# A change to a kernel

A Trainium2 kernel in raw Bass. Each change is traced through the code before it is run; then its result is given, and at the end why.

## The inputs

From the reference program:

~~~python
kernel_name = 'mk_gnn_ffn_d1_gnn_r8_4ca9d3'
~~~

The reference program's inputs, by name, type and shape:

~~~text
x: float32 [6250, 256]
src: int32 [206250]
dst: int32 [206250]
edge_type_16: int32 [206250]
L0_gnn_Wf: float32 [16, 256, 256]
L0_gnn_Wb: float32 [16, 256, 256]
L0_gnn_loop_weight: float32 [256, 256]
L0_gnn_forward_bias: float32 [256]
L0_gnn_backward_bias: float32 [256]
L0_gnn_self_bias: float32 [256]
L0_ffn_attention_mask: float32 [8, 1, 1, 512]
L0_ffn_wr: float32 [256, 1]
L0_ffn_br: float32 [1]
L0_ffn_w1: float32 [256, 1024]
L0_ffn_b1: float32 [1024]
L0_ffn_w2: float32 [1024, 256]
L0_ffn_b2: float32 [256]
~~~

## The kernel

This version passes the check below. Parts that the changes do not touch are left out, as marked.

~~~python
from contextlib import ExitStack
import numpy as np
import concourse.bass as bass
from concourse import mybir
F32 = mybir.dt.float32
BF16 = mybir.dt.bfloat16
I32 = mybir.dt.int32
ALU = mybir.AluOpType
ACT = mybir.ActivationFunctionType
AX = mybir.AxisListType
P = 128
TOP = 0x40000000
# ... lines 13 to 21 left out
def gnn_ffn_kernel(nc, x, src, dst, etype, wf, wb, loop_w, fwd_bias, bwd_bias, self_bias,
                   wr, br, w1, b1, w2, b2, table_f, table_b, x_self, out):
    N, D = x.shape
    E = src.shape[0]
    R = wf.shape[0]
    H = w1.shape[1]
    NB = -(-N // P)
    LAST = N - (NB - 1) * P
    KC = D // P
    HC = H // P
    PAD_ROW = N * R
    EP = 125
    EC = E // EP
    PADS = P - 1
    PASSES = NB
    KEYS = 107 * 16
    K_TOP = max(1, N // 2) - 1
    assert EP * EC == E and EC + PADS <= LANE and N <= 1 << 13 and D == 256
    assert NB % 7 == 0 and NB % 4 == 1
    assert PASSES * TILES * P >= E + NB * PADS and KEYS >= (PASSES + 1) * TILES
    SENTINEL = TOP | (NB << 24) | PAD_ROW
    PB = R * D // 512
    PARTS = 21
    ROW_STAGES = LANE_BITS * (LANE_BITS + 1) // 2 + 1
    ROW_PASSES = 10
    MERGE_PASSES = 4
    SPLIT = ROW_PASSES + 7 * MERGE_PASSES
    RING = 22
    SELF_AT = 6
# ... lines 51 to 56 stand in the diff
            return ctx.enter_context(nc.sbuf_tensor(name, shape, dt))
        def pb(name, shape, dt=F32):
            return ctx.enter_context(nc.psum_tensor(name, shape, dt))
        def sem(name):
            return ctx.enter_context(nc.semaphore(name))
        h_mem = sb("h_mem", [P, NB * D])
        h = h_mem[:, :].rearrange("p (b d) -> p b d", d=D)
        acc_mem = sb("acc_mem", [P, NB * (D + 1)])
        acc = acc_mem[:, :].rearrange("p (b c) -> p b c", c=D + 1)
        skeys = acc_mem[:, 0:2 * LANE].rearrange("p (a f) -> p a f", a=2)
        skeys_i = skeys.bitcast(I32)
        HELD_AT = NB - 3 * LANE // D
        held = h_mem[:, HELD_AT * D:NB * D].rearrange("p (a f) -> p a f", a=3)
        assert RING % 2 == 0 and SPLIT % 2 == 0 and RING + 2 <= HELD_AT <= SPLIT + 2
        work = [acc_mem[:, (2 + a) * LANE:(3 + a) * LANE] for a in range(2)]
        work_i = [w.bitcast(I32) for w in work]
        typ_i = acc_mem[:, 4 * LANE:4 * LANE + EC].bitcast(I32)
        xt2 = acc_mem[:, 0:NB * KC * P].rearrange("p (b c n) -> p b c n", b=NB, c=KC)
        w_mem = sb("w_mem", [P, KC * R * D])
        wrel = w_mem[:, :].rearrange("p (c r o) -> p c r o", c=KC, r=R)
        w1_sb = w_mem[:, 0:KC * H].rearrange("p (c m) -> p c m", c=KC)
        w2_sb = w_mem[:, KC * H:KC * H + HC * D].rearrange("p (c o) -> p c o", c=HC)
        g_mem = sb("g_mem", [P, HALF * (D + 1)])
        grow = g_mem[:, :].rearrange("p (s c) -> p s c", c=D + 1)
        hot_hi = g_mem[:, 0:HIST * 8].bitcast(BF16).rearrange("p (a c v) -> p a c v", a=2, v=8)
        oh_mem = sb("oh_mem", [P, 2 * HALF * P])
        onehot = oh_mem[:, :].rearrange("p (a s n) -> p a s n", a=2, s=HALF)
        hot_lo = oh_mem[:, 0:HIST * 8].bitcast(BF16).rearrange("p (a c v) -> p a c v", a=2, v=8)
        hid = oh_mem[:, 0:HC * 512].rearrange("p (c n) -> p c n", c=HC)
        stage = sb("stage", [P, 2, R * D // 2])
        keys = sb("keys", [P, PASSES * TILES + KEYS], I32)
        ends_i = [keys[:, a * EC:(a + 1) * EC] for a in range(2)]
        loop_sb = sb("loop_sb", [P, KC, D])
        ident = sb("ident", [P, P])
        iota_f = sb("iota_f", [P, P])
        xh = sb("xh", [P, 2, D])
        xts = sb("xts", [P, 2, KC, P])
        bias_bc = sb("bias_bc", [P, 4, D])
        first_at = [4 * LANE + EC]
        def first(size):
            first_at[0] += size
            return acc_mem[:, first_at[0] - size:first_at[0]]
# ... lines 99 to 106 left out
        sgn3 = sb("sgn3", [P, 3, 8])
        small_i = sb("small_i", [P, 16], I32)
        sgn = sb("sgn", [P, 8])
        sgn2 = sb("sgn2", [P, 8])
        padn = sb("padn", [P, 4])
        stats = stage[:, 1, 0:NB * 6].rearrange("p (b c) -> p b c", c=6)
        mv = sb("mv", [P, NB, 2])
        mneg = sb("mneg", [P, NB])
        rstd = sb("rstd", [P, NB])
        lt = sb("lt", [P, NB])
        rows_i = sb("rows_i", [P, 2, HALF + 3], I32)
        loc_i = sb("loc_i", [P, 2, HALF + 3], I32)
        loc_f = sb("loc_f", [P, 2, HALF + 3])
        pad_f = sb("pad_f", [P, 2, HALF + 3])
        blk_i = sb("blk_i", [1, 2, HALF + 3], I32)
        late_at = [0]
        def late(*shape):
            size = int(np.prod(shape))
            at = g_mem[:, late_at[0]:late_at[0] + size]
# ... lines 126 to 132 stand in the diff
        cmp_f = stage[:, 0, 0:WAYS * NB].rearrange("p (w b) -> p w b", w=WAYS)
        cnt_f = late(2, WAYS)
        steps_f = late(WAYS + 1)
        thr = sb("thr", [P, 4])
        tie = late(4, NB)
        wr_sb = sb("wr_sb", [P, KC])
        b1_sb = sb("b1_sb", [P, HC])
# ... lines 140 to 146 stand in the diff
        ring = bank[0:4]
        pj = bank[4:6]
        ps_t = bank[6]
        ps_s = bank[7]
        names = ("x_in edges_in bias_in wf_in wb_in loop_in ffn_in const_ready dve_chain stats_ready "
# ... lines 152 to 158 stand in the diff
        stage_free = [sem("stage_free_lo"), sem("stage_free_hi")]
        gathered = [sem(f"gathered{n}") for n in range(HALF)]
        out_done = [sem("out_done0"), sem("out_done1")]
        block = ctx.enter_context(nc.Block())
        @block.sync
        def _(sp):
            for a in range(2):
                sp.sem_inc(stage_free[a], 1)
            sp.sem_inc(S["ring_in"], 16)
# ... lines 168 to 172 left out
            for c in range(KC):
                sp.dma_start(wrel[:, c], wf[:, c * P:(c + 1) * P, :].rearrange("r p o -> p r o")).then_inc(S["wf_in"], 16)
            sp.dma_start(typ_i[0:EP, :], etype.rearrange("(p c) -> p c", c=EC)).then_inc(S["edges_in"], 16)
            for c in range(KC):
                sp.dma_start(loop_sb[:, c], loop_w[c * P:(c + 1) * P, :]).then_inc(S["loop_in"], 16)
                sp.dma_start(wr_sb[:, c:c + 1], wr[c * P:(c + 1) * P, :]).then_inc(S["bias_in"], 16)
            for n, b in enumerate((fwd_bias, bwd_bias, self_bias, b2)):
                sp.dma_start(bias_bc[:, n, :], b.rearrange("(a d) -> a d", a=1).broadcast_to([P, D])).then_inc(S["bias_in"], 16)
            sp.dma_start(b1_sb[:, :], b1.rearrange("(c p) -> p c", p=P), allow_slow_non_contiguous=True).then_inc(S["bias_in"], 16)
            sp.dma_start(br_sb[:, :], br.rearrange("(a d) -> a d", a=1).broadcast_to([P, 1])).then_inc(S["bias_in"], 16)
            def turn_ring(i, slot, following):
                at = h[:, RING + slot, :]
                sp.wait_ge(S["h_ready"], 2 * i + 3)
                sp.dma_start(x_self[bass.ds(i * P, P), :], at).then_inc(S["ring_out"], 16)
                if following:
                    sp.wait_ge(S["ring_out"], (i - RING + 1) * 16)
                    sp.dma_start(at, x[bass.ds((i + 2) * P, P), :]).then_inc(S["ring_in"], 16)
            def restore(start, stop):
                sp.dma_start(h[:, start:stop, :], x_self[start * P:stop * P, :].rearrange("(b p) d -> p b d", p=P)).then_inc(S["restored"], 16)
            def store_block(table, i, n, between=None):
                t = table.rearrange("(b p r) d -> b p (r d)", p=P, r=R)
                for a in range(2):
                    sp.wait_ge(S["proj_out"], n * PB + (a + 1) * (PB // 2) + 2)
                    sp.dma_start(t[bass.ds(i, 1), :, a * (R * D // 2):(a + 1) * (R * D // 2)].rearrange("a p f -> (a p) f"),
                                 stage[:, a, :]).then_inc(stored[a], 16)
                    sp.wait_ge(stored[a], (n + 1) * 16)
                    sp.sem_inc(stage_free[a], 1)
                    if a == 0 and between is not None:
                        between()
            with sp.Fori(0, NB) as i:
                store_block(table_f, i, i)
            sp.wait_ge(S["proj_done"], NB * PB)
            for c in range(KC):
                sp.dma_start(wrel[:, c], wb[:, c * P:(c + 1) * P, :].rearrange("r p o -> p r o")).then_inc(S["wb_in"], 16)
            with sp.Fori(0, RING) as i:
                store_block(table_b, i, i + NB)
            with sp.Fori(RING // 2, SPLIT // 2) as j:
# ... lines 210 to 217 left out
            sp.wait_ge(S["ring_out"], (SPLIT + 2 - RING) * 16)
            restore(RING, RING + 2)
            restore(SPLIT, SPLIT + 2)
            with sp.Fori(SPLIT + 2, NB) as i:
# ... lines 222 to 225 left out
            with sp.Fori(0, (NB - 1) // 2) as i:
                for a in range(2):
                    sp.wait_ge(S["fin_ready"], 2 * i + a + 2)
                    sp.dma_start(out[bass.ds(i * 2 * P + a * P, P), :], h[:, bass.ds(2 * i + a, 1), :].rearrange("p a d -> p (a d)")).then_inc(out_done[a], 16)
            sp.wait_ge(S["fin_ready"], NB + 1)
# ... lines 231 to 234 left out
        def _(pool):
# ... lines 236 to 249 left out
            g.memset(grow[:, :, D:D + 1], 1.0).then_inc(S["pool_const"], 1)
            def gather(table, i):
                for t in range(TILES):
# ... lines 253 to 256 left out
                    pool.sem_inc(S["gather_go"], 1)
                    g.indirect_dma_start(grow[:, s, 0:D], None, table,
                                         bass.IndirectOffsetOnAxis(rows_i[:, half, s:s + 1], 0)).then_inc(gathered[s], 16)
# ... lines 260 to 262 left out
            with pool.Fori(0, PASSES) as i:
# ... lines 264 to 266 left out
            with pool.Fori(PASSES, 2 * PASSES) as i:
                gather(table_b, i)
            pool.wait_ge(S["mm_done"], 2 * PASSES * TILES + HALF)
            g.memset(ones[:, :], 1.0).then_inc(S["pool_const"], 1)
            pool.wait_ge(S["pool_const"], 12)
            g.affine_select(out=tri[:, :], in_=ones[:, :], compare_op=ALU.is_gt, fill=0.0,
                            base=0, pattern=[[1, P]], channel_multiplier=-1).then_inc(S["pool_const"], 1)
        @block.scalar
        def _(act):
            a_ = nc.scalar
# ... lines 277 to 282 stand in the diff
                a_.activation(xh[:, 0, :], h[:, bass.ds(i if at is None else at, 1), :].rearrange("p a d -> p (a d)"), ACT.Identity,
                              bias=mneg[:, bass.ds(i, 1)]).then_inc(S["xh_part"], 1)
                act.wait_ge(S["xh_part"], n + 1)
                a_.activation(xh[:, 1, :], xh[:, 0, :], ACT.Copy, scale=rstd[:, bass.ds(i, 1)]).then_inc(S["xh_ready"], 1)
            def copy_turned(n, odd):
                act.wait_ge(S["turned"], n + 2)
                a_.activation(xts[:, odd, :, :].rearrange("p c n -> p (c n)"), ps_t[:, odd * KC * P:(odd + 1) * KC * P],
                              ACT.Copy).then_inc(S["xt_ready"], 1)
            def one_hots(i, half):
                act.wait_ge(S["half_ready"], 2 * i + half + 1)
                for s in range(HALF):
                    a_.activation(onehot[:, half, s, :], iota_f[:, :], ACT.Abs, bias=loc_f[:, half, s:s + 1]).then_inc(S["hot_parts"], 1)
                act.wait_ge(S["hot_parts"], (2 * i + half + 1) * HALF)
                both = onehot[:, half, :, :].rearrange("p s n -> p (s n)")
                a_.activation(both, both, ACT.Relu, scale=-1.0, bias=1.0).then_inc(S["onehots_ready"], 1)
            def project_out(n, following, odd, i=None, at=None):
                if following is not None:
                    norm_block(following, n + 1, at)
                for k in range(PB):
                    half, at = k // (PB // 2), k % (PB // 2) * 512
                    if k == TURN_AT and following is not None:
                        copy_turned(n + 1, 1 - odd)
# ... lines 305 to 307 left out
                    a_.activation(stage[:, half, at:at + 512], pj[k % 2][:, :], ACT.Copy).then_inc(S["proj_out"], 1)
                    if i is not None and k == 4:
                        one_hots(i + 1, 0)
                if i is not None:
                    one_hots(i + 1, 1)
            def project_pairs(start, stop, base):
                with act.Fori(start // 2, stop // 2) as j:
                    for a in range(2):
                        project_out(2 * j + a + base, 2 * j + a + 1, (a + base) % 2, 2 * j + a if base else None)
            norm_block(0, 0)
            copy_turned(0, 0)
# ... lines 319 to 323 left out
            def project_ring(i, a):
                act.wait_ge(S["ring_in"], (i + 1 - RING) * 16)
                project_out(i + NB, i + 1, (a + NB) % 2, i, RING + 1 - a)
            with act.Fori(RING // 2, SPLIT // 2) as j:
                for a in range(2):
                    project_ring(2 * j + a, a)
            project_ring(SPLIT, 0)
            act.wait_ge(S["x_in"], 64)
# ... lines 332 to 364 stand in the diff
            act.wait_ge(S["y_done"], NB - 1)
            hidden(NB // 4, P)
        @block.vector
        def _(dve):
            v = nc.vector
            links = [0]
            for name in ("h_ready", "fin_ready"):
                dve.sem_inc(S[name], 1)
            def link(*ins):
                for x_ in ins:
                    links[0] += 1
                    x_.then_inc(S["dve_chain"], 1)
                dve.wait_ge(S["dve_chain"], links[0])
            dve.wait_ge(S["pool_const"], 10)
            link(v.memset(skeys[:, :, :], bits_as_float(SENTINEL)),
                 v.tensor_copy(iota_f[:, :], iota_i[:, :]))
# ... lines 381 to 383 left out
            def step(*ins):
                for x_ in ins:
                    local[0] += 1
                    x_.then_inc(S["loop_chain"], 1)
                dve.wait_ge(S["loop_chain"], local[0])
            def end_steps():
                local[0] = 0
                dve.sem_clear(S["loop_chain"])
            def finish_statistics(mean, var, neg, inv_std, t):
                step(v.tensor_scalar(neg, mean, -1.0, None, ALU.mult),
                     v.tensor_scalar(var, var, 1.0, EPS, ALU.mult, ALU.add))
                step(v.tensor_scalar(t.bitcast(I32), var.bitcast(I32), 1, None, ALU.logical_shift_right))
                step(v.tensor_scalar(inv_std.bitcast(I32), t.bitcast(I32), -1.0, float(0x5F3759DF), ALU.mult, ALU.add))
                for _ in range(3):
                    step(v.tensor_tensor(t, inv_std, inv_std, ALU.mult))
                    step(v.tensor_tensor(t, t, var, ALU.mult))
                    step(v.tensor_scalar(t, t, -0.5, 1.5, ALU.mult, ALU.add))
                    step(v.tensor_tensor(inv_std, inv_std, t, ALU.mult))
# ... lines 402 to 404 left out
            link(v.tensor_copy(inv[:, :], mv[:, :, 1]))
            finish_statistics(mv[:, :, 0], inv[:, :], mneg[:, :], rstd[:, :], lt[:, :])
            end_steps()
            v.tensor_copy(padn[:, 3:4], iota_f[:, 0:1]).then_inc(S["stats_ready"], 1)
            link(*[v.tensor_scalar(small_i[:, 8 + b:9 + b], small_i[:, b:b + 1], b, 1,
                                   ALU.logical_shift_right, ALU.bitwise_and) for b in range(7)])
            link(v.tensor_scalar(sgn[:, 0:7], small_i[:, 8:15], -2.0, 1.0, ALU.mult, ALU.add))
            link(v.tensor_tensor(sgn2[:, 1:7], sgn[:, 0:6], sgn[:, 1:7], ALU.mult))
# ... lines 413 to 416 left out
            link(v.tensor_copy(padn[:, 0:2], small_i[:, 8:10]),
                 v.tensor_copy(iota_f[:, :], hist_s[:, :].bitcast(I32)),
                 v.tensor_copy(sel_lo, hist_c[:, :].bitcast(I32)))
            link(v.tensor_scalar(blkmask, iota_f[:, :], padn[:, 0:1], None, ALU.is_equal),
                 v.tensor_scalar(sel_hi, iota_f[:, 0:64], padn[:, 1:2], None, ALU.is_equal),
                 v.tensor_scalar(sel_lo, sel_lo, padn[:, 1:2], None, ALU.is_equal))
            link(v.tensor_copy(iota_f[:, :], iota_i[:, :]))
            dve.wait_ge(S["edges_in"], 48)
            W = HIST - 6
            for d in range(2):
# ... lines 427 to 429 left out
                for c in range(EC // W):
# ... lines 431 to 433 left out
                    for digit, hot in ((0, hot_hi), (1, hot_lo)):
                        v.tensor_tensor(hot[0:EP, n % 2, 0:W, :],
                                        work_i[digit][0:EP, c * W:(c + 1) * W].unsqueeze(2).broadcast_to([EP, W, 8]),
                                        iota_f[0:EP, 0:8].unsqueeze(1).broadcast_to([EP, W, 8]),
                                        ALU.is_equal).then_inc(S["hot_ready"], 1)
                dve.wait_ge(S["hot_ready"], 2 * (d + 1) * (EC // W))
            for d in range(2):
                dve.wait_ge(S["hist_chunk"], 2 * (EC // W))
                v.tensor_tensor(hist_s[:, :], bank[d][:, 0:P], blkmask, ALU.mult).then_inc(S["hist_masked"], 1)
                dve.wait_ge(S["hist_sum"], d + 1)
                v.tensor_tensor(hist_c[:, :], bank[2][:, 0:64], sel_lo, ALU.mult).then_inc(S["hist_picked"], 1)
                dve.wait_ge(S["hist_total"], d + 1)
                link(v.tensor_scalar(small_i[0:64, 8:9], bank[3][0:64, 0:1], -1.0, None, ALU.mult))
                link(v.tensor_scalar(small_i[0:64, 9:10], small_i[0:64, 8:9], P - 1, None, ALU.bitwise_and))
                link(v.tensor_copy(padn[0:64, 0:1], small_i[0:64, 9:10]))
                link(v.tensor_scalar(small_i[0:64, 10:11], small_i[0:64, 0:1], 24, TOP, ALU.logical_shift_left, ALU.bitwise_or))
                link(v.tensor_tensor(hist_s[0:64, :].bitcast(I32), pad_i[0:64, :],
                                     small_i[0:64, 10:11].broadcast_to([64, P]), ALU.bitwise_or),
                     v.tensor_scalar(work[0][0:64, 0:P], iota_f[0:64, :], padn[0:64, 0:1], None, ALU.is_lt))
# ... lines 453 to 542 left out
            def only_from(c, least, step):
# ... lines 544 to 549 left out
                with dve.Else():
                    if now[2] % 2 != was[2] % 2:
                        v.tensor_copy(now[0], was[0]).then_inc(done, now[1] - was[1])
                    else:
                        dve.sem_inc(done, now[1] - was[1])
            def merge_half(c, part, half, lanes):
# ... lines 556 to 576 left out
                elif part == 2:
                    only_from(c, 5, lambda: (quadrants(1), negate(sgn3[:, 2, bass.ds(c, 1)])))
# ... lines 579 to 584 left out
            with dve.Fori(0, 7) as c:
# ... lines 586 to 589 left out
            def copy_keys(d, q, source):
                dve.wait_ge(S["keys_out"], 4 * d + q + 1)
                to = keys[:, d * PASSES * TILES:d * PASSES * TILES + KEYS].rearrange("p (r c) -> p c r", c=16)
                v.tensor_copy(to[:, 4 * q:4 * q + 4, :],
                              source[:, :].bitcast(I32).rearrange("p (c r) -> p c r", c=4)[:, :, 0:KEYS // 16]).then_inc(S["keys_copied"], 1)
            for q in range(4):
                copy_keys(0, q, bank[q])
            dve.wait_ge(S["keys_copied"], 4)
            def stage_half(i, half, wait):
                kt = keys[:, bass.ds(i * TILES + half * HALF, HALF)]
                v.tensor_scalar(rows_i[:, half, 0:HALF], kt, (1 << ROW_BITS) - 1, None, ALU.bitwise_and).then_inc(S["cmp_ready"], 1)
                v.tensor_scalar(loc_i[:, half, 0:HALF], kt, ROW_BITS, P - 1, ALU.logical_shift_right, ALU.bitwise_and).then_inc(S["cmp_ready"], 1)
                v.tensor_scalar(blk_i[0:1, half, 0:HALF], kt[0:1, :], 24, 63,
                                ALU.logical_shift_right, ALU.bitwise_and).then_inc(S["cmp_ready"], 1)
                dve.wait_ge(S["cmp_ready"], wait + 3)
                v.tensor_scalar(pad_f[:, half, 0:HALF], rows_i[:, half, 0:HALF], float(PAD_ROW), -1000.0,
                                ALU.is_ge, ALU.mult).then_inc(S["cmp_ready"], 1)
                v.tensor_scalar(blk_i[0:1, half, 0:HALF], blk_i[0:1, half, 0:HALF], float(NB - 1), None, ALU.min).then_inc(S["cmp_ready"], 1)
                dve.wait_ge(S["cmp_ready"], wait + 5)
# ... lines 609 to 611 left out
            dve.wait_ge(S["turned"], NB + 2)
            link(v.tensor_copy(held[:, 0, :], skeys[:, 1, :]))
            link(v.memset(acc_mem[:, :], 0.0))
            dve.sem_inc(S["added"], 4)
            def load_blocks(i, half):
                dve.wait_ge(S["half_ready"], 2 * i + half + 1)
                dve.sem_inc(S["blocks_go"], 1)
                _, blocks = nc.values_load_multi_w_load_instructions(
                    blk_i[0:1, half, 0:HALF], engines=(mybir.EngineType.DVE,), min_val=0, max_val=NB - 1,
                    skip_runtime_bounds_check_because="the block is masked to six bits and clamped to the last one")
                return blocks
            def add_tile(i, t, blk):
                dve.wait_ge(S["mm_done"], TILES * i + t + HALF + 1)
                dve.wait_ge(S["added"], TILES * i + t + 4)
                to = acc[:, bass.ds(blk, 1), :].rearrange("p a c -> p (a c)")
                v.tensor_tensor(to, ring[t % 4][:, 0:D + 1], to, ALU.add).then_inc(S["added"], 1)
            def self_loop(i, at):
                hb = h[:, bass.ds(at, 1), :].rearrange("p a d -> p (a d)")
                dve.wait_ge(S["self_done"], i + 1)
                v.scalar_tensor_tensor(out=hb, in0=ps_s[:, 0:D], scalar=2.0, in1=hb, op0=ALU.mult, op1=ALU.add).then_inc(S["h_ready"], 1)
                dve.wait_ge(S["h_ready"], 2 * i + 2)
                v.tensor_tensor(hb, hb, bias_bc[:, 2, :], ALU.add).then_inc(S["h_ready"], 1)
            def add_tiles(i, between=None, at=None):
                for half in range(2):
                    blocks = load_blocks(i, half)
                    for s in range(HALF):
                        t = half * HALF + s
                        add_tile(i, t, blocks[s])
                        if between is not None:
                            between(t)
                        if t == SELF_AT and at is not None:
                            self_loop(i, at)
                    stage_half(i + 1, half, 10 * (i + 1) + 5 * half)
            dve.wait_ge(S["bias_in"], (KC + 6) * 16)
            bufs = [held[:, 1, :], held[:, 2, :]]
            for i in range(ROW_PASSES):
# ... lines 648 to 651 left out
                add_tiles(i, sort_rows, i)
            def merge_passes(start, stop, ringed):
                with dve.Fori(start, stop) as c:
                    for a in range(MERGE_PASSES):
# ... lines 656 to 660 left out
                        add_tiles(i, merge, RING + a % 2 if ringed else i)
# ... lines 662 to 664 left out
            for q in range(4):
                copy_keys(1, q, ps_t)
            dve.wait_ge(S["keys_copied"], 8)
            v.memset(h[:, NB - 1, :], 0.0).then_inc(S["held_free"], 1)
            for a in range(2):
                add_tiles(SPLIT + a, None, RING + a)
            with dve.Fori(SPLIT + 2, PASSES) as i:
                add_tiles(i, None, i)
            def fold_scales(d):
# ... lines 674 to 702 stand in the diff
                finish_statistics(mv[:, 0:CHUNK, 0], lt[:, 0:CHUNK], mneg[:, bass.ds(c * CHUNK, CHUNK)],
                                  rstd[:, bass.ds(c * CHUNK, CHUNK)], lt[:, CHUNK:2 * CHUNK])
                end_steps()
                v.tensor_copy(padn[:, 3:4], iota_f[:, 0:1]).then_inc(S["stats_ready"], 1)
            dve.wait_ge(S["wt_done"], NB)
            link(v.tensor_scalar(wts[:, :], ps_s[:, 0:NB], br_sb[:, 0:1], None, ALU.add))
            link(v.tensor_scalar(wts[:, :], wts[:, :], 0.0, None, ALU.add))
            wt_i = wts[:, :].bitcast(I32)
            link(v.tensor_scalar(key_i[:, 0, :], wt_i, 31, None, ALU.arith_shift_right))
# ... lines 712 to 716 left out
            link(v.tensor_scalar(key_f[:, 0, NB - 1:NB], key_f[:, 0, NB - 1:NB], 1.0, None, ALU.add))
            link(v.tensor_scalar(thr[:, 2:3], small_i[:, 0:1], float(LAST), None, ALU.is_lt))
            link(v.tensor_scalar(key_f[:, 0, NB - 1:NB], key_f[:, 0, NB - 1:NB], thr[:, 2:3], -1.0, ALU.mult, ALU.add))
            link(v.tensor_scalar(steps_f[:, 0:WAYS], iota_f[:, 1:WAYS + 1], 1.0, None, ALU.mult))
            rounds = 0
            for phase in range(2):
                if phase == 1:
                    link(v.tensor_scalar(tie[:, 0, :], key_f[:, 0, :], thr[:, 0:1], None, ALU.is_equal),
                         v.tensor_scalar(tie[:, 1, :], key_f[:, 0, :], thr[:, 0:1], 65537.0, ALU.is_gt, ALU.mult),
                         v.tensor_scalar(tie[:, 2, :], key_f[:, 1, :], 1.0, None, ALU.add))
                    link(v.tensor_tensor(tie[:, 0, :], tie[:, 0, :], tie[:, 2, :], ALU.mult))
                    link(v.tensor_tensor(tie[:, 0, :], tie[:, 0, :], tie[:, 1, :], ALU.add))
                    link(v.tensor_scalar(key_f[:, 0, :], tie[:, 0, :], -1.0, None, ALU.add))
                link(v.memset(thr[:, 0:1], 0.0))
                for step in (4096.0, 256.0, 16.0, 1.0):
                    link(v.tensor_scalar(cnt_f[:, 0, :], steps_f[:, 0:WAYS], step, thr[:, 0:1], ALU.mult, ALU.add))
                    link(v.tensor_tensor(cmp_f, key_f[:, 0, :].unsqueeze(1).broadcast_to([P, WAYS, NB]),
                                         cnt_f[:, 0, :].unsqueeze(2).broadcast_to([P, WAYS, NB]), ALU.is_ge))
                    v.tensor_reduce(cnt_f[:, 1, :], cmp_f, AX.X, ALU.add).then_inc(S["wt_ready"], 1)
                    rounds += 1
                    dve.wait_ge(S["cnt_done"], rounds)
                    link(v.tensor_scalar(cnt_f[:, 1, :], ps_t[:, 0:WAYS], float(K_TOP), step, ALU.is_ge, ALU.mult))
                    link(v.tensor_reduce(thr[:, 1:2], cnt_f[:, 1, :], AX.X, ALU.add))
                    link(v.tensor_tensor(thr[:, 0:1], thr[:, 0:1], thr[:, 1:2], ALU.add))
            link(v.tensor_scalar(tie[:, 0, :], key_f[:, 0, :], thr[:, 0:1], None, ALU.is_gt))
            v.tensor_scalar(tie[:, 1, :], key_f[:, 0, :], thr[:, 0:1], None, ALU.is_equal).then_inc(S["wt_ready"], 1)
            rounds += 1
            dve.wait_ge(S["cnt_done"], rounds)
            link(v.tensor_reduce(thr[:, 1:2], ps_t[:, 0:NB], AX.X, ALU.add),
                 v.tensor_copy(tie[:, 2, :], ps_t[:, NB:2 * NB]),
                 v.memset(key_f[:, 1, :], 0.0))
            link(v.tensor_scalar(thr[:, 1:2], thr[:, 1:2], -1.0, float(K_TOP), ALU.mult, ALU.add),
                 v.tensor_tensor_scan(tie[:, 3, :], tie[:, 2, :], key_f[:, 1, :], 0.0, ALU.add, ALU.add))
            link(v.tensor_tensor(tie[:, 3, :], tie[:, 3, :], tie[:, 2, :], ALU.subtract))
            link(v.tensor_tensor(tie[:, 3, :], tie[:, 3, :], ps_t[:, 2 * NB:3 * NB], ALU.add))
            link(v.tensor_scalar(tie[:, 3, :], tie[:, 3, :], thr[:, 1:2], None, ALU.is_lt))
# ... lines 753 to 778 stand in the diff
            pe.sem_inc(S["mm_done"], HALF)
            pe.sem_inc(S["turned"], 1)
            def count_chunk(n):
                d, c, W = n // 5, n % 5, HIST // 16
                pe.wait_ge(S["hot_ready"], 2 * n + 2)
                for k in range(W):
                    last = te.matmul(bank[d][:, 0:P], hot_hi[0:EP, n % 2, 16 * k:16 * k + 16, :].rearrange("p c v -> p (c v)"),
                                     hot_lo[0:EP, n % 2, 16 * k:16 * k + 16, :].rearrange("p c v -> p (c v)"),
                                     start=c == 0 and k == 0, stop=c == 4 and k == W - 1)
                last.then_inc(S["hist_chunk"], 1)
            def pick_counts(n):
                d = n // 2
                if n % 2 == 0:
                    pe.wait_ge(S["hist_masked"], d + 1)
                    te.matmul(bank[2][:, 0:64], hist_s[:, :], sel_hi, start=True, stop=True).then_inc(S["hist_sum"], 1)
                else:
                    pe.wait_ge(S["hist_picked"], d + 1)
                    te.matmul(bank[3][0:64, 0:1], hist_c[:, :], one, start=True, stop=True).then_inc(S["hist_total"], 1)
            def turn_block(n, odd):
                pe.wait_ge(S["xh_ready"], n + 1)
                for c in range(KC):
                    at = (odd * KC + c) * P
                    last = te.transpose(ps_t[:, at:at + P], xh[:, 1, c * P:(c + 1) * P], ident[:, :])
                last.then_inc(S["turned"], 1)
            def project_bank(n, k, odd):
                pe.wait_ge(S["proj_out"], PB * n + k + 1)
                for c in range(KC):
                    last = te.matmul(pj[k % 2][:, :], xts[:, odd, c, :], wrel[:, c, 2 * k:2 * k + 2, :].rearrange("p r o -> p (r o)"),
                                     start=c == 0, stop=c == KC - 1)
                last.then_inc(S["proj_done"], 1)
            def project(n, odd, between=None):
                pe.wait_ge(S["xt_ready"], n + 2)
                for k in range(PB):
                    if k == TURN_AT:
                        turn_block(n + 1, 1 - odd)
                    project_bank(n, k, odd)
                    if between is not None:
                        between(k)
            pe.wait_ge(S["pool_const"], 10)
            turn_block(0, 0)
            pe.wait_ge(S["wf_in"], KC * 16)
# ... lines 820 to 826 left out
            with pe.Fori(3, (NB - 1) // 2) as j:
# ... lines 828 to 830 left out
            def turn_keys(d, lanes, q, to):
                for c in range(4):
                    at = (4 * q + c) * P
                    last = te.transpose(to[:, c * P:(c + 1) * P], lanes[:, at:at + P], ident[:, :])
                last.then_inc(S["keys_out"], 1)
            pe.wait_ge(S["sorted_ready"], 1)
            for q in range(4):
                turn_keys(0, skeys[:, 0, :], q, bank[q])
            def sum_tile(i, t):
# ... lines 840 to 844 left out
                te.matmul(ring[t % 4][:, 0:D + 1], onehot[:, half, s, :], grow[:, s, :], start=True, stop=True).then_inc(S["mm_done"], 1)
            pe.wait_ge(S["wb_in"], KC * 16)
            pe.wait_ge(S["loop_in"], KC * 16)
            def forward_pass(i, odd, turn_next):
                n = i + NB
                pe.wait_ge(S["xt_ready"], n + 2)
                pe.wait_ge(S["h_ready"], 2 * i + 1)
                for c in range(KC):
                    last = te.matmul(ps_s[:, 0:D], xts[:, odd, c, :], loop_sb[:, c, :], start=c == 0, stop=c == KC - 1)
                last.then_inc(S["self_done"], 1)
                for t in range(2):
                    sum_tile(i, t)
                for k in range(PB):
                    if k == TURN_AT and turn_next:
                        turn_block(n + 1, 1 - odd)
                    project_bank(n, k, odd)
                    for t in range(2 + 4 * k, 2 + 4 * k + 4):
                        sum_tile(i, t)
            with pe.Fori(0, SPLIT // 2) as j:
# ... lines 864 to 866 left out
            pe.wait_ge(S["xt_ready"], SPLIT + NB + 2)
            for q in range(4):
                if q:
                    pe.wait_ge(S["keys_copied"], 4 + q)
                turn_keys(1, held[:, 0, :], q, ps_t)
            pe.wait_ge(S["keys_copied"], 8)
            with pe.Fori(SPLIT // 2, (NB - 1) // 2) as j:
                for a in range(2):
                    forward_pass(2 * j + a, (a + NB) % 2, True)
            forward_pass(NB - 1, (2 * NB - 1) % 2, False)
# ... lines 877 to 891 stand in the diff
                pe.wait_ge(S["wt_ready"], n + 1)
                if n < 8:
                    te.matmul(ps_t[:, 0:WAYS], ones[:, :], cnt_f[:, 1, :], start=True, stop=True).then_inc(S["cnt_done"], 1)
# ... lines 895 to 901 stand in the diff
                    for c in range(KC):
# ... lines 903 to 935 stand in the diff
       "b1": "L0_ffn_b1", "w2": "L0_ffn_w2", "b2": "L0_ffn_b2"}
def kernel(**inputs):
    import concourse.bacc as bacc
    from concourse.bass_utils import run_bass_kernel_spmd
    nc = bacc.Bacc("TRN2", target_bir_lowering=False, num_devices=1)
    arrays, args = {}, {}
    for name, given in INS.items():
        a = np.ascontiguousarray(inputs[given])
# ... lines 944 to 947 left out
    rows = -(-n // P) * P * rels
    for name in ("table_f", "table_b"):
        args[name] = nc.dram_tensor(name, (rows, d), F32).ap()
# ... lines 951 to 955 left out
~~~

## The check

Each version is built for the chip and then run in the instruction-level simulator with its race detector on. The run must end, and the outputs must be finite and agree with the reference within bounds. A version can fail by a data race, a semaphore race, a deadlock, NaN or inf, wrong values, a read of memory that it has not written, or a refusal by the build. The simulator fills memory that was never written with NaN and refuses most reads of bytes that still belong to an earlier tile. The race detector takes semaphore waits and drains, with what follows from them, as order. Queue order serves between TensorE's matmuls and transposes, except in the row-tile case below; on another engine it does not order a compute instruction's write after an earlier compute instruction's read, whatever the distance. It also counts as data races, when nothing orders them, two engines on one PSUM bank and 32-partition quadrant, reads included; two matmuls from different row tiles of one tiling mode into one bank and quadrant; and two Pool instructions in which different Q7 cores both read or both write the same 16 partitions, the cores being counted from each operand's start partition. A wait on an engine's compute instruction covers its earlier compute instructions. Most reads of SBUF or PSUM bytes last written under another tensor's name are refused, padding included.

## Change 1, to the kernel above

~~~diff
--- before.py
+++ after.py
@@ -51,6 +51,8 @@
     TURN_AT = PB - 2
     CHUNK = 7
     EARLY = 4
+    NORMS = 2 * CHUNK
+    assert (EARLY - 1) * NORMS + CHUNK == NB
     WAYS = 15
     with ExitStack() as ctx:
         def sb(name, shape, dt=F32):
@@ -126,7 +128,7 @@
             late_at[0] += size
             return at if len(shape) == 1 else at.rearrange("p (a b) -> p a b", a=shape[0])
         inv = sb("inv", [P, NB])
-        has = sb("has", [P, NB])
+        has = sb("has", [P, 2, NB])
         wts = late(NB)
         key_i = late(2, NB).bitcast(I32)
         key_f = late(2, NB)
@@ -140,7 +142,7 @@
         br_sb = sb("br_sb", [P, 1])
         wsel = late(NB)
         y_kept = w_mem[:, KC * H + HC * D:KC * H + HC * D + EARLY * 4 * D].rearrange("p (b d) -> p b d", d=D)
-        ybuf = late(2, D)
+        ybuf = late(8, D)
         tri = late(P)
         ones = late(P)
         bank = [pb(f"bank{n}", [P, 512]) for n in range(8)]
@@ -152,7 +154,7 @@
                  "hot_ready hist_chunk hist_masked hist_sum hist_picked hist_total "
                  "keys_out keys_copied sorted_ready held_free stage_done xh_part xh_ready turned xt_ready "
                  "proj_done proj_out half_ready hot_parts onehots_ready mm_done added self_done h_ready "
-                 "ring_out ring_in restored wt_done wt_ready cmp_ready cnt_done y_out loop_chain fin_steps hid_done hid_ready "
+                 "ring_out ring_in restored wt_done wt_ready cmp_ready cnt_done y_out loop_chain fin_steps folded zeroed hid_done hid_ready "
                  "y_done fin_ready gather_go blocks_go pool_const xt2_ready wt_mask").split()
         S = {n: sem(n) for n in names}
         stored = [sem("stored_lo"), sem("stored_hi")]
@@ -277,6 +279,7 @@
             act.sem_inc(S["proj_out"], 2)
             act.sem_inc(S["xt_ready"], 1)
             act.sem_inc(S["xt2_ready"], 1)
+            act.sem_inc(S["y_out"], 4)
             act.wait_ge(S["stats_ready"], 1)
             def norm_block(i, n, at=None):
                 act.wait_ge(S["turned"], n + 1)
@@ -332,33 +335,53 @@
             project_out(SPLIT + 1 + NB, SPLIT + 2, (1 + NB) % 2, SPLIT + 1)
             project_pairs(SPLIT + 2, NB - 1, NB)
             project_out(2 * NB - 1, None, (2 * NB - 1) % 2, NB - 1)
+            with act.Fori(0, NB // CHUNK) as c:
+                act.wait_ge(S["folded"], c + 1)
+                a_.activation(acc[:, bass.ds(c * CHUNK, CHUNK), :].rearrange("p b c -> p (b c)"),
+                              iota_f[:, 0:1].broadcast_to([P, CHUNK * (D + 1)]), ACT.Copy).then_inc(S["zeroed"], 1)
             with act.Fori(PASSES, 2 * PASSES - 1) as i:
                 for half in range(2):
                     one_hots(i + 1, half)
-            def norm_chunk(c):
-                act.wait_ge(S["stats_ready"], c + 2)
-                with act.Fori(CHUNK * c, CHUNK * (c + 1)) as i:
-                    norm_block(i, i + 2 * NB)
-                    act.wait_ge(S["turned"], i + 2 * NB + 2)
-                    a_.activation(xts[:, 0, :, :].rearrange("p c n -> p (c n)"), ps_t[:, 0:KC * P], ACT.Copy).then_inc(S["xt_ready"], 1)
-                    a_.activation(xt2[:, bass.ds(i, 1)].rearrange("p a c n -> p (a c n)"), ps_t[:, 0:KC * P],
-                                  ACT.Copy).then_inc(S["xt2_ready"], 1)
-            def hidden(g, width):
+            def copy_late(i, odd):
+                copy_turned(i + 2 * NB, odd)
+                a_.activation(xt2[:, bass.ds(i, 1)].rearrange("p a c n -> p (a c n)"), ps_t[:, odd * KC * P:(odd + 1) * KC * P],
+                              ACT.Copy).then_inc(S["xt2_ready"], 1)
+            def hidden(g, width, between=None):
                 for m in range(HC):
                     act.wait_ge(S["hid_done"], g * HC + m + 1)
                     a_.activation(hid[:, m, 0:width], bank[m % 2][:, 0:width], ACT.Gelu_apprx_tanh,
                                   bias=b1_sb[:, m:m + 1]).then_inc(S["hid_ready"], 1)
-            def keep(g):
+                    if between is not None:
+                        between(m)
+            def keep(g, between=None):
                 for q in range(4):
+                    if between is not None:
+                        between(2 * q)
                     act.wait_ge(S["y_done"], 4 * g + q + 1)
-                    a_.activation(y_kept[:, 4 * g + q, :], bank[2 + q][:, 0:D], ACT.Copy).then_inc(S["y_out"], 1)
-            norm_chunk(0)
+                    a_.activation(y_kept[:, bass.ds(4 * g + q, 1), :].rearrange("p a d -> p (a d)"), bank[2 + q][:, 0:D],
+                                  ACT.Copy).then_inc(S["y_out"], 1)
+                    if between is not None:
+                        between(2 * q + 1)
+            act.wait_ge(S["stats_ready"], 2)
+            norm_block(0, 2 * NB)
+            for i in range(CHUNK):
+                if i + 1 < CHUNK:
+                    norm_block(i + 1, i + 1 + 2 * NB)
+                copy_late(i, i % 2)
             act.wait_ge(S["ffn_in"], 32)
-            for g in range(EARLY):
-                hidden(g, 4 * P)
-                keep(g)
-                for c in range(2 * g + 1, min(2 * g + 3, NB // CHUNK)):
-                    norm_chunk(c)
+            with act.Fori(0, EARLY - 1) as g:
+                def norm_next(n):
+                    i = CHUNK + NORMS * g + n
+                    if 0 < n <= NORMS:
+                        copy_late(i - 1, (CHUNK + n - 1) % 2)
+                    if n < NORMS:
+                        if n % CHUNK == 0:
+                            act.wait_ge(S["stats_ready"], 2 * g + n // CHUNK + 3)
+                        norm_block(i, i + 2 * NB)
+                hidden(g, 4 * P, norm_next)
+                keep(g, lambda k: norm_next(HC + k))
+            hidden(EARLY - 1, 4 * P)
+            keep(EARLY - 1)
             with act.Fori(EARLY, NB // 4) as g:
                 act.wait_ge(S["y_done"], 4 * g)
                 hidden(g, 4 * P)
@@ -674,29 +697,36 @@
                 dve.wait_ge(S["added"], (d + 1) * PASSES * TILES + 4)
                 dve.wait_ge(S["h_ready"], 2 * NB + 1)
                 link(v.tensor_scalar(inv[:, :], acc[:, :, D], 1.0, None, ALU.max),
-                     v.tensor_scalar(has[:, :], acc[:, :, D], 1.0, None, ALU.min))
+                     v.tensor_scalar(has[:, d, :], acc[:, :, D], 1.0, None, ALU.min))
                 link(v.reciprocal(inv[:, :], inv[:, :]))
-                link(v.tensor_tensor(inv[:, :], inv[:, :], has[:, :], ALU.mult))
-            def fold_chunk(d, c):
+                link(v.tensor_tensor(inv[:, :], inv[:, :], has[:, d, :], ALU.mult))
+            def fold_sums(c):
                 rows = [h[:, bass.ds(c * CHUNK + b, 1), :].rearrange("p a d -> p (a d)") for b in range(CHUNK)]
                 step(*[v.scalar_tensor_tensor(
                     out=rows[b], in0=acc[:, bass.ds(c * CHUNK + b, 1), 0:D].rearrange("p a d -> p (a d)"),
                     scalar=inv[:, bass.ds(c * CHUNK + b, 1)], in1=rows[b], op0=ALU.mult, op1=ALU.add) for b in range(CHUNK)])
-                step(*[v.scalar_tensor_tensor(
-                    out=rows[b], in0=bias_bc[:, d, :], scalar=has[:, bass.ds(c * CHUNK + b, 1)],
-                    in1=rows[b], op0=ALU.mult, op1=ALU.add) for b in range(CHUNK)])
                 return rows
+            def fold_bias(d, i):
+                hb = h[:, bass.ds(i, 1), :].rearrange("p a d -> p (a d)")
+                return v.scalar_tensor_tensor(out=hb, in0=bias_bc[:, d, :], scalar=has[:, d, bass.ds(i, 1)], in1=hb,
+                                              op0=ALU.mult, op1=ALU.add)
             dve.wait_ge(S["restored"], 3 * 16)
             fold_scales(0)
             with dve.Fori(0, NB // CHUNK) as c:
-                fold_chunk(0, c)
+                fold_sums(c)
                 end_steps()
-            link(v.memset(acc_mem[:, :], 0.0))
+                v.tensor_copy(padn[:, 3:4], iota_f[:, 0:1]).then_inc(S["folded"], 1)
+            dve.wait_ge(S["zeroed"], NB // CHUNK)
             with dve.Fori(PASSES, 2 * PASSES) as i:
-                add_tiles(i)
+                def bias_on_the_way(t):
+                    if t == SELF_AT:
+                        fold_bias(0, i - PASSES).then_inc(S["h_ready"], 1)
+                add_tiles(i, bias_on_the_way)
+            dve.wait_ge(S["h_ready"], 3 * NB + 1)
             fold_scales(1)
             with dve.Fori(0, NB // CHUNK) as c:
-                rows = fold_chunk(1, c)
+                rows = fold_sums(c)
+                step(*[fold_bias(1, c * CHUNK + b) for b in range(CHUNK)])
                 step(*[v.bn_stats(stats[:, b, :], rows[b]) for b in range(CHUNK)])
                 step(*[v.bn_aggr(mv[:, b, :], stats[:, b, :]) for b in range(CHUNK)])
                 step(v.tensor_copy(lt[:, 0:CHUNK], mv[:, 0:CHUNK, 1]))
@@ -753,26 +783,29 @@
             link(v.tensor_tensor(tie[:, 3, :], tie[:, 3, :], tie[:, 1, :], ALU.mult))
             link(v.tensor_tensor(tie[:, 3, :], tie[:, 3, :], tie[:, 0, :], ALU.add))
             link(v.tensor_tensor(wsel[:, :], tie[:, 3, :], wts[:, :], ALU.mult))
-            def finish_block(i, second):
-                hb = h[:, bass.ds(i, 1), :].rearrange("p a d -> p (a d)")
-                v.tensor_scalar(ybuf[:, 0, :], hb, mneg[:, bass.ds(i, 1)], rstd[:, bass.ds(i, 1)],
-                                ALU.add, ALU.mult).then_inc(S["fin_steps"], 1)
-                v.tensor_tensor(ybuf[:, 1, :], second, bias_bc[:, 3, :], ALU.add).then_inc(S["fin_steps"], 1)
-                dve.wait_ge(S["fin_steps"], 3 * i + 1)
-                v.tensor_tensor(hb, hb, ybuf[:, 0, :], ALU.add).then_inc(S["fin_steps"], 1)
-                dve.wait_ge(S["fin_steps"], 3 * i + 3)
-                v.scalar_tensor_tensor(out=hb, in0=ybuf[:, 1, :], scalar=wsel[:, bass.ds(i, 1)], in1=hb,
-                                       op0=ALU.mult, op1=ALU.add).then_inc(S["fin_ready"], 1)
-                dve.wait_ge(S["fin_ready"], i + 2)
-            dve.wait_ge(S["y_out"], 4 * EARLY)
-            with dve.Fori(0, 4 * EARLY) as i:
-                finish_block(i, y_kept[:, bass.ds(i, 1), :].rearrange("p a d -> p (a d)"))
+            def finish_blocks(g, seconds):
+                n = len(seconds)
+                rows = [h[:, bass.ds(4 * g + q, 1), :].rearrange("p a d -> p (a d)") for q in range(n)]
+                for q in range(n):
+                    v.tensor_scalar(ybuf[:, q, :], rows[q], mneg[:, bass.ds(4 * g + q, 1)], rstd[:, bass.ds(4 * g + q, 1)],
+                                    ALU.add, ALU.mult).then_inc(S["fin_steps"], 1)
+                dve.wait_ge(S["fin_steps"], 12 * g + n)
+                for q in range(n):
+                    v.tensor_tensor(rows[q], rows[q], ybuf[:, q, :], ALU.add).then_inc(S["fin_steps"], 1)
+                for q in range(n):
+                    dve.wait_ge(S["y_done"], 4 * g + q + 1)
+                    v.tensor_tensor(ybuf[:, 4 + q, :], seconds[q], bias_bc[:, 3, :], ALU.add).then_inc(S["fin_steps"], 1)
+                dve.wait_ge(S["fin_steps"], 12 * g + 3 * n)
+                for q in range(n):
+                    v.scalar_tensor_tensor(out=rows[q], in0=ybuf[:, 4 + q, :], scalar=wsel[:, bass.ds(4 * g + q, 1)],
+                                           in1=rows[q], op0=ALU.mult, op1=ALU.add).then_inc(S["fin_ready"], 1)
+                dve.wait_ge(S["fin_ready"], 4 * g + n + 1)
+            dve.wait_ge(S["y_out"], 4 * EARLY + 4)
+            with dve.Fori(0, EARLY) as g:
+                finish_blocks(g, [y_kept[:, bass.ds(4 * g + q, 1), :].rearrange("p a d -> p (a d)") for q in range(4)])
             with dve.Fori(EARLY, NB // 4) as g:
-                for q in range(4):
-                    dve.wait_ge(S["y_done"], 4 * g + q + 1)
-                    finish_block(4 * g + q, bank[2 + q][:, 0:D])
-            dve.wait_ge(S["y_done"], NB)
-            finish_block(NB - 1, bank[2][:, 0:D])
+                finish_blocks(g, [bank[2 + q][:, 0:D] for q in range(4)])
+            finish_blocks(NB // 4, [bank[2][:, 0:D]])
         @block.tensor
         def _(pe):
             te = nc.tensor
@@ -877,15 +910,15 @@
             with pe.Fori(PASSES, 2 * PASSES) as i:
                 for t in range(TILES):
                     sum_tile(i, t)
-            def norm_chunk(c):
-                with pe.Fori(CHUNK * c, CHUNK * (c + 1)) as i:
-                    pe.wait_ge(S["xt2_ready"], i + 1)
-                    turn_block(i + 2 * NB, 0)
-                    pe.wait_ge(S["xt2_ready"], i + 2)
-                    for k in range(KC):
-                        last = te.matmul(ps_s[:, bass.ds(i, 1)], xts[:, 0, k, :], wr_sb[:, k:k + 1],
-                                         start=k == 0, stop=k == KC - 1)
-                    last.then_inc(S["wt_done"], 1)
+            def router(i, odd):
+                pe.wait_ge(S["xt2_ready"], i + 2)
+                for k in range(KC):
+                    last = te.matmul(ps_s[:, bass.ds(i, 1)], xts[:, odd, k, :], wr_sb[:, k:k + 1],
+                                     start=k == 0, stop=k == KC - 1)
+                last.then_inc(S["wt_done"], 1)
+            def turn_late(i, odd):
+                pe.wait_ge(S["xt2_ready"], i + 1)
+                turn_block(i + 2 * NB, odd)
             def count_round(n):
                 if n == 0:
                     pe.wait_ge(S["pool_const"], 13)
@@ -895,7 +928,7 @@
                 else:
                     te.matmul(ps_t[:, 0:2 * NB], ones[:, :], tie[:, 0:2, :].rearrange("p a b -> p (a b)"), start=True, stop=True)
                     te.matmul(ps_t[:, 2 * NB:3 * NB], tri[:, :], tie[:, 1, :], start=True, stop=True).then_inc(S["cnt_done"], 1)
-            def ffn_group(g, blocks, rounds=0):
+            def ffn_group(g, blocks, between=None, early=True):
                 for m in range(HC):
                     if m >= 2:
                         pe.wait_ge(S["hid_ready"], g * HC + m - 1)
@@ -903,33 +936,43 @@
                         last = te.matmul(bank[m % 2][:, 0:blocks * P], w1_sb[:, c, m * P:(m + 1) * P],
                                          xt2[:, bass.ds(g * 4, blocks), c, :], start=c == 0, stop=c == KC - 1)
                     last.then_inc(S["hid_done"], 1)
-                    if rounds and m % 2:
-                        count_round(m // 2)
+                    if between is not None:
+                        between(m)
                 for q in range(blocks):
+                    if early:
+                        pe.wait_ge(S["y_out"], 4 * g + q + 1)
+                    else:
+                        pe.wait_ge(S["fin_ready"], 4 * (g - 1) + q + 2)
                     for m in range(HC):
                         if q == 0:
                             pe.wait_ge(S["hid_ready"], g * HC + m + 1)
                         last = te.matmul(bank[2 + q][:, 0:D], hid[:, m, q * P:(q + 1) * P], w2_sb[:, m, :],
                                          start=m == 0, stop=m == HC - 1)
+                        if between is not None and m == HC // 2 - 1:
+                            between(HC + 2 * q)
                     last.then_inc(S["y_done"], 1)
-                    if rounds:
-                        count_round(4 + q)
-            norm_chunk(0)
+                    if between is not None:
+                        between(HC + 2 * q + 1)
+            for i in range(CHUNK + 1):
+                if i < CHUNK:
+                    turn_late(i, i % 2)
+                if i > 0:
+                    router(i - 1, (i - 1) % 2)
             pe.wait_ge(S["ffn_in"], 32)
-            for g in range(EARLY):
-                if g:
-                    pe.wait_ge(S["y_out"], 4 * g)
-                ffn_group(g, 4, rounds=9 if g == EARLY - 1 else 0)
-                for c in range(2 * g + 1, min(2 * g + 3, NB // CHUNK)):
-                    norm_chunk(c)
-            pe.wait_ge(S["y_out"], 4 * EARLY)
+            with pe.Fori(0, EARLY - 1) as g:
+                def norm_next(n):
+                    i = CHUNK + NORMS * g + n
+                    if 1 < n <= NORMS + 1:
+                        router(i - 2, (CHUNK + n) % 2)
+                    if 0 < n <= NORMS:
+                        turn_late(i - 1, (CHUNK + n - 1) % 2)
+                ffn_group(g, 4, norm_next)
+            ffn_group(EARLY - 1, 4, lambda n: count_round(n // 2) if n % 2 else None)
             count_round(8)
             ffn_group(EARLY, 4)
             with pe.Fori(EARLY + 1, NB // 4) as g:
-                pe.wait_ge(S["fin_ready"], 4 * g + 1)
-                ffn_group(g, 4)
-            pe.wait_ge(S["fin_ready"], NB)
-            ffn_group(NB // 4, 1)
+                ffn_group(g, 4, early=False)
+            ffn_group(NB // 4, 1, early=False)
 INS = {"x": "x", "src": "src", "dst": "dst", "etype": "edge_type_16", "wf": "L0_gnn_Wf", "wb": "L0_gnn_Wb",
        "loop_w": "L0_gnn_loop_weight", "fwd_bias": "L0_gnn_forward_bias", "bwd_bias": "L0_gnn_backward_bias",
        "self_bias": "L0_gnn_self_bias", "wr": "L0_ffn_wr", "br": "L0_ffn_br", "w1": "L0_ffn_w1",
~~~

### Trace

**1. Inventory, in diff order.**
- Constants: `NORMS = 2 * CHUNK` = 14, with an assert.
- `has` becomes [P, 2, NB]; `ybuf` becomes `late(8, D)`; semaphores `folded` and `zeroed` are new.
- ACT: `y_out` starts at 4; a new loop zeroes `acc`; `copy_late` uses both halves of `ps_t`; norms are woven into `hidden`/`keep`; `g` becomes a loop variable.
- DVE: `fold_sums` and `fold_bias` split; the bias of direction 0 moves into the backward passes; the `memset` of `acc_mem` goes; `finish_blocks` works on four rows.
- PE: `router` and `turn_late` are woven into `ffn_group`; waits on `y_out`/`fin_ready` become per bank.

**2. Sizes.** The assert gives 3*14+7 = 49 = NB. `k == 4` and `etype` 16 suggest R = 16: PB = 8, TILES = 2+32 = 34, HALF = 17. `y_kept` must end within KC*R*D = 8192: for HC = 8, 2048+2048+4096 = 8192, exact. The late area: 49+98+98+30+16+196+49+2048+128+128 = 2840 floats, against 17*257 = 4369 in `g_mem`. It fits.

**3. SBUF total.** The large tensors in bytes: 50176+50372+32768+17476+17408+16384+13512+2048+512+512+2048+2048+4096 = 209360. Printed small ones are about 2668, `has` included at 392. The sum is 212028, against about 208 KiB usable by the Trainium skill's SBUF page. Growth is 196 bytes and several hundred remain. Lines 99 to 106 are left out and may hold more, though `first()` places its pieces in `acc_mem`. No overflow is shown; a small uncertainty remains.

**4. Is `acc` zeroed safely?** DVE runs `fold_sums(c)`, whose `step` waits for its readers, then a copy increments `folded`. ACT waits `folded >= c+1` and writes blocks 7c..7c+6. The next DVE chunk reads 7(c+1) onward, disjoint. Column D of all blocks was read in `fold_scales(0)`, closed by `link`. The source `iota_f[:, 0:1]` was restored from `iota_i`; `steps_f` takes columns 1..15 as 1..15, so column 0 is 0. DVE waits `zeroed >= 7` before adding. Can ACT stall before this loop? Its preceding `one_hots(NB, ...)` needs `stage_half` of pass 48, which DVE does before folding. ACT's next `one_hots(50, ...)` needs pass 49, after zeroing. No cycle.

**5. Moved bias.** `h_ready` is 1+2*49 = 99 after the self loops; 49 more give 148 = 3NB+1, the new wait. Block i-49 was closed by `step` in `fold_sums(c)`; `has[:, 0]` was closed by `link`, and direction 1 writes another plane. Addition order stays sum, bias, sum, bias, so the router input does not change numerically.

**6. Does `ps_t`, now used in halves, collide between PE and ACT?** Both halves are bank 6, so order is essential. `turn_late(i)` waits `xt2_ready >= i+1`; starting at 1, that means block i-1's second copy is done, and it covers the `xts` copy in front. The copy of i waits `turned >= i+2NB+2`, reached only by transpose i. Accesses alternate strictly.

**7. `xts` reuse.** The PE preamble runs turn 0, turn 1, router 0, turn 2, router 1, ... router 6. The copy of block 2 overwrites half 0 and waits on turn 2, issued after router 0; a PE wait covers earlier PE work. In the loop the order is router b-1, turn b. Parity at g=0: block 7 is turned at n=1 with (7+0)%2 = 1, copied with 1, routed at n=2 with 9%2 = 1. NORMS is even, so parity holds for every g; block 48 comes at n=14 (g=2), parity 0, and its router at n=15, also 0.

**8. Coverage of n.** PE calls 0..7 in the hidden part and 8..15 in the y part; ACT calls the same. ACT norms blocks 7+14g..20+14g and PE routes them all. `stats_ready` at g=0,n=0 is 3, at n=7 is 4; at g=2,n=7 it is 8 for chunk 6, equal to c+2.

**9. Deadlock in the weave?** PE step n needs ACT step n-1 (`xh_ready`, `xt2_ready`); ACT step n needs PE step n. At m=2 PE needs `hid_ready` 1 and router 7 needs ACT's copy at n=1, whose gelu needs only matmul m=1. At n=8 PE calls inside q=0 after m=3; ACT calls it before waiting `y_done`. At n=9 ACT has passed `y_done` 4g+1, and PE has issued it. No cycle at the middle or the end. The interrupted accumulation is in bank 2+q, while the inserted work uses banks 6 and 7, so no `has_written` bits are disturbed.

**10. Y banks.** g=0,q=0 needs `y_out` 1 of 4. g=1,q=0 needs 5, the first kept copy. g=4,q=3 needs 20, the total 4+16. g=5,q needs `fin_ready` 18+q, which is block 16+q finished. g=12 needs 46, block 44. Hidden buffers: `keep` passes all four `y_done` before the next `hidden`; banks 0 and 1 are guarded by `hid_ready`.

**11. Count rounds.** Odd n 1,3,..15 give 0..7, then `count_round(8)`: nine as DVE expects. `wt_done` reaches 49 before them, and DVE needs nothing from group 3 for them.

**12. `finish_blocks`.** Steps per group are 12; waits 12g+4 and 12g+12 cover ybuf and row writes; the last group waits 145 and 147. `fin_ready` ends each group of four at 4g+5. Reuse of `ybuf[:, q]` and `ybuf[:, 4+q]` follows those waits. SP wants 2i+a+2, exactly that row's last write. DVE reads each bank after its `y_done`.

**13. `xt2` over `acc`.** Block i ends at column 256(i+1), below 257(i+1), so only chunks already folded are overwritten. Group 3 needs blocks 12..15, long ready. `tri` and `ones` move, but Pool writes them after `mm_done` is complete, and PE waits `pool_const` 13.

**14. Weighing.** No fault was found. The riskiest access is PE transposing into one half of bank 6 beside ACT's reads of the other; `pe.wait_ge(S["xt2_ready"], i + 1)` closes it. What remains is unseen SBUF allocation and register pressure from the longer loop bodies. The forecast is a pass.

Verdict before the run: it passes the check (chance of passing: 86 in 100).

### Result

The version passed the check.

## Why change 1 passed

A near version failed with a data race:

~~~text
PsumBankConflict: PSUM bank conflict (core 0): PE WRITE(bank6) and the earlier Activation READ(bank6) both use PSUM bank 6, partitions 0-31, and nothing orders them: the earlier instruction is Activation instruction #4619 and engine PE is only synchronized with Activation instructions through #4617.
Prior Instruction I-2080 : ACT Activation out=[dt.float32@acc_mem_set:[[12593, 128], [1, 256]]] in=[dt.float32@bank6_set:[[512, 128], [1, 256]], 0, 1, 0] func=ActivationFunctionType.Copy  update:S[xt2_ready]++1
[cut]
~~~

From that version to this one:

~~~diff
--- before.py
+++ after.py
@@ -956,7 +956,5 @@
             for i in range(CHUNK + 1):
                 if i < CHUNK:
-                    if i >= 2:
-                        pe.wait_ge(S["xt2_ready"], i)
-                    turn_block(i + 2 * NB, i % 2)
+                    turn_late(i, i % 2)
                 if i > 0:
                     router(i - 1, (i - 1) % 2)
~~~

The easiest place to break was bank 6. The change turns even blocks into one half of `ps_t` and odd blocks into the other, while ACT copies a turned block out twice. Different halves are still one bank on the same quadrants, and the Trainium skill's PSUM page says disjoint columns do not avoid a collision between two engines.

ACT issues `norm_block(i + 1, i + 1 + 2 * NB)` before `copy_late(i, i % 2)`. Block 1's `xh_ready` can therefore arrive while block 0 is still being copied, and that wait alone does not hold back PE's transpose. What holds it is `pe.wait_ge(S["xt2_ready"], i + 1)` in `turn_late`. The semaphore starts at 1 and reaches i+1 with the second copy of block i-1.

The near version waited only for `i`, and only from i = 2, which covers block i-2. Its message names the ACT read of bank 6 that updates `xt2_ready` (#4619), with PE synchronized only through #4617. The source access pattern prints no offset, so the pair is likely block 0's second copy against block 1's transpose. The differing lines restore exactly that wait. The same bank and quadrant rule is in the skill and in the message.

The trace in hindsight. Step 6 decided it: "Both halves are bank 6, so order is essential", closed with `xt2_ready >= i+1`, the very wait that the near version weakened. Recounted: 209360 + 2668 = 212028 bytes, 2840 late floats, `h_ready` 148, `y_out` 20, `fin_ready` 46 for block 44, and nine count rounds all hold. R = 16 in step 2 and HC = 8 were inferred from other lines. Step 3 left lines 99 to 106 open, and most of the `pool_const` increments behind step 13's 13 are not printed. The pass settles the doubt about SBUF space and registers for the build. It does not show the chip's behaviour.

To carry over. When a PSUM buffer is split into alternating halves for double buffering, check that both halves do not share a bank and quadrant. If they do, the writer must wait for the other engine's last read of the previous block, not of the block before that.
